# A change to a kernel

A Trainium2 kernel in raw Bass. Each change is traced through the code before it is run; then its result is given, and at the end why.

## The inputs

From the reference program:

~~~python
kernel_name = 'mk_gnn_resnorm_d4_gnn_r8_66ef4c'
~~~

The reference program's inputs, by name, type and shape:

~~~text
x: float32 [6250, 128]
src: int32 [100000]
dst: int32 [100000]
edge_type_32: int32 [100000]
edge_weight: float32 [100000]
L0_gnn_W_lin: float32 [128, 128]
L0_gnn_b_lin: float32 [128]
L0_gnn_W_att: float32 [256, 4]
L0_gnn_b_att: float32 [4]
L1_gnn_W1: float32 [128, 128]
L1_gnn_b1: float32 [128]
L1_gnn_W2: float32 [128, 128]
L1_gnn_b2: float32 [128]
L2_gnn_W_r: float32 [32, 128, 128]
L2_gnn_Wq_w: float32 [128, 128]
L2_gnn_Wq_b: float32 [128]
L2_gnn_Wk_w: float32 [384, 128]
L2_gnn_Wk_b: float32 [128]
L2_gnn_rule_emb: float32 [100, 128]
L2_gnn_bias: float32 [128]
L2_gnn_ln_gamma: float32 [128]
L2_gnn_ln_beta: float32 [128]
L2_gnn_rule_ids: int32 [4]
L3_gnn_W: float32 [128, 128]
L3_gnn_a_src: float32 [128]
L3_gnn_a_dst: float32 [128]
L3_gnn_bias: float32 [128]
~~~

## The kernel

This version passes the check below. Parts that the changes do not touch are left out, as marked.

~~~python
from contextlib import ExitStack
import concourse.bass as bass
from concourse import mybir
P = 128
D = 128
N_NODES = 6250
N_EDGES = 100000
HEADS = 4
TYPES = 32
RULES = 4
NB = 50
NP = P * NB
# ... lines 13 to 18 left out
KRING = 6
# ... lines 20 to 32 left out
QROW = D + TYPES + RULES
# ... lines 34 to 40 left out
    def __init__(self, nc, name):
        self.nc, self.name, self.ctx, self.sems = nc, name, ExitStack(), []
# ... lines 43 to 50 left out
    def sb(self, name, shape, dt=F32):
        return self.ctx.enter_context(self.nc.sbuf_tensor(f"{self.name}_{name}", shape, dt))
    def ps(self, name, shape, dt=F32):
        return self.ctx.enter_context(self.nc.psum_tensor(f"{self.name}_{name}", shape, dt))
    def sem(self, name):
        self.sems.append(self.nc.alloc_semaphore(f"{self.name}_{name}"))
        return self.sems[-1]
# ... lines 58 to 61 left out
    return nc.Fori(0, count, engines=(e,), head_slot={e: 0})
def hold(eng, sem, value):
    eng.wait_ge(sem, value)
    eng.nop(nofuse=True)
class Chain:
    def __init__(self, eng, sem):
        self.eng, self.sem, self.n, self.step, self.per, self.k = eng, sem, 0, None, 0, 0
# ... lines 69 to 89 left out
def bc_mid(ap, n):
    return ap.unsqueeze(1).to_broadcast([ap.shape[0], n, ap.shape[1]])
def bc_last(ap, n):
    return ap.unsqueeze(2).to_broadcast([ap.shape[0], ap.shape[1], n])
# ... lines 94 to 126 left out
    def __init__(self, nc, s, g, keys, pay=None):
# ... lines 128 to 133 left out
            self.copied = s.sem("copied")
# ... lines 135 to 137 left out
        self.turns = len(self.steps) - self.stages
        self.result = len(self.steps) % 2
        self.per = 5 if pay else 2
        self.late = 2 if pay else 0
# ... lines 142 to 237 left out
    def __init__(self, nc, s, g, name, raw, turns):
        self.nc, self.g, self.raw, self.turns = nc, g, raw, turns
        self.hi, self.lo = s.sb(name + "hib", [P, NC], BF16), s.sb(name + "lob", [P, NC], BF16)
        self.oh, self.ol = s.sb(name + "oh", [P, RING2, P, TALLY], BF16), s.sb(name + "ol", [P, RING2, NB, TALLY], BF16)
        self.table = s.ps(name + "tally", [P, NB])
        self.offered, self.tallied, self.counted = s.sem(name + "offered"), s.sem(name + "tallied"), s.sem(name + "counted")
        self.batches = NC // TALLY
# ... lines 245 to 279 left out
def sort_by_source(nc, g, a, wide, keys, rows, sjn, raw, count_src, count_dst, src_s, at_dst):
    W8 = D + 2 * HEADS
    groups = [list(range(b, min(b + 3, NB))) for b in range(0, NB, 3)]
    with Space(nc, "sa") as s:
# ... lines 284 to 291 left out
        xT = s.sb("xT", [P, 2, 3, P])
# ... lines 293 to 297 left out
        hi, lo = s.sb("hi", [P, NC]), s.sb("lo", [P, NC])
        tallies = [Tally(nc, s, g, name, raw[:, k], net.turns) for k, name in enumerate(("s", "t"))]
        ready, io, vs, filled = s.sem("ready"), s.sem("io"), s.sem("vs"), s.sem("filled")
        edges, plain, nodes, weights, other, padded = (s.sem(n) for n in ("edges", "plain", "nodes", "weights", "other", "padded"))
# ... lines 302 to 306 left out
        with s.block() as block:
# ... lines 308 to 357 left out
            def _(pe):
# ... lines 359 to 385 left out
                def count(t_):
# ... lines 387 to 467 left out
def sort_by_target(nc, g, a, wide, keys, pay, counts, starts, at_dst, sjn, sj, got, rows, orders, sent):
    with Space(nc, "sd") as s:
        tmp = s.sb("tmp", [P, WIDE], I32)
        back = s.sb("back", [P, NC], I32)
        part = s.sb("part", [P, NC], I32)
        nothing, rowed = s.sb("nothing", [1, W3]), s.sem("rowed")
# ... lines 474 to 476 left out
        hi, lo = s.sb("hi", [P, NC]), s.sb("lo", [P, NC])
# ... lines 478 to 481 left out
        numbered, placed = s.sem("numbered"), s.sem("placed")
        with s.block() as block:
# ... lines 484 to 490 left out
            def _(eng):
# ... lines 492 to 501 left out
                def place(t):
# ... lines 503 to 550 left out
class Order:
    def __init__(self, s, name, by_strand=False):
# ... lines 553 to 561 left out
WIDTH, RING, ACCS = 16, 6, 2
BATCHES = [(lo, lo + WIDTH) for lo in range(0, NC - WIDTH, WIDTH)] + [(NC - WIDTH, NC - WIDTH // 2), (NC - WIDTH // 2, NC)]
class Aside:
# ... lines 565 to 568 left out
    def on_vector(self, eng, chain, k):
        pass
# ... lines 571 to 574 left out
    def on_tensor(self, pe, k):
        pass
def halved(hot):
    return [hot[:, 0:NB // 2], hot[:, NB // 2:NB]]
class Picks:
    def __init__(self, nc, s, g, nodes, hot, columns):
        self.nc, self.g, self.nodes, self.hot, self.columns = nc, g, nodes, hot, columns
        self.count, self.parts, at = len(columns), [], 0
        for piece in hot:
            self.parts.append((at, min(at + piece.shape[1], NB)))
            at += piece.shape[1]
        self.base, self.names = s.sb("pbase", [P, 1]), s.sb("pnames", [P, NB])
        self.code, self.found = s.ps("pcode", [P, P]), s.ps("pfound", [P, nodes.shape[2]])
        self.coded, self.hotted, self.summed, self.placed = (s.sem("p" + n) for n in ("coded", "hotted", "summed", "placed"))
    def start(self, chain):
        v = self.nc.vector
        chain(v.tensor_scalar(self.base[:], self.g.part[:], float(NB), None, ALU.mult))
        chain(v.tensor_scalar(self.names[:], self.g.iota[:, 0:NB], self.base[:, 0:1], None, ALU.add))
    def on_vector(self, eng, k):
# ... lines 594 to 597 left out
        for i, (lo, hi) in enumerate(self.parts):
# ... lines 599 to 602 left out
    def landed(self, eng, k):
        if k < self.count:
            eng.wait_ge(self.placed, k + 1)
    def name(self, k):
        j = self.columns[k]
        self.nc.tensor.matmul(self.code[:], self.g.src[:, j:j + 1].to_broadcast([P, P]), self.g.ident[:],
                              start=True, stop=True).then_inc(self.coded, 1)
    def on_tensor(self, pe, k):
# ... lines 611 to 617 left out
        for i, (lo, hi) in enumerate(self.parts):
# ... lines 619 to 631 left out
def sum_messages(nc, name, g, order, table, prefix, width, weigh, aside, spot):
    with Space(nc, name) as s:
# ... lines 634 to 636 left out
        acc = s.sb("acc", [P, ACCS, WIDTH, wide])
        idx = s.sb("idx", [P, NC], I32)
        aside.psum(s)
        ys, us, es, weighed, summed = s.sem("ys"), s.sem("us"), s.sem("es"), s.sem("weighed"), s.sem("summed")
        indexed = s.sem("indexed")
        got = [s.sem(f"got{r}") for r in range(RING)]
        stored = [s.sem(f"sto{r}") for r in range(ACCS)]
        w = weigh(nc, s, us, es, weighed, order, rows, msg, acc)
        picks = Picks(nc, s, g, *spot, [hi - 1 for lo, hi in BATCHES if hi - lo == WIDTH])
        def landed(k):
            return 16 * sum(BATCHES[m][1] - BATCHES[m][0] - (m < picks.count) for m in range(k % RING, k + 1, RING))
# ... lines 648 to 651 left out
        with s.block() as block:
            @block.vector
            def _(eng):
# ... lines 655 to 661 left out
                for k, (lo, hi) in enumerate(BATCHES):
# ... lines 663 to 672 left out
                    for u in range(hi - lo):
                        if lo + u:
                            eng.wait_ge(summed, lo + u)
                        v.scalar_tensor_tensor(acc[:, c, u, 0:D], sum_before(k, u)[:, 0:D], w.factor(k, lo, u), msg[:, u],
                                               ALU.mult, ALU.add).then_inc(summed, 1)
                eng.wait_ge(summed, NC)
# ... lines 679 to 693 left out
            def _(pool):
                pool.wait_ge(indexed, 1)
                for k, (lo, hi) in enumerate(BATCHES):
# ... lines 697 to 699 left out
                    for u in range(hi - lo - (k < picks.count)):
                        nc.gpsimd.indirect_dma_start(out=rows[:, k % RING, u, :], out_offset=None, in_=table,
                                                     in_offset=bass.IndirectOffsetOnAxis(ap=idx[:, lo + u:lo + u + 1], axis=0)).then_inc(got[k % RING], 16)
            @block.sync
            def _(sp):
                out = prefix[0:EP].rearrange("(p j) f -> p (j f)", j=NC)
                for k, (lo, hi) in enumerate(BATCHES):
                    sp.wait_ge(summed, hi)
                    sp.dma_start(out[:, lo * wide:hi * wide], acc[:, k % ACCS, 0:hi - lo].rearrange("p u f -> p (u f)")).then_inc(stored[k % ACCS], 16)
                for r in range(ACCS):
                    sp.wait_ge(stored[r], 16 * len(range(r, len(BATCHES), ACCS)))
class Online3:
    wide = D + 2
    def __init__(self, sd, ends):
        self.sd, self.ends = sd, ends
# ... lines 715 to 717 left out
        self.nc, self.us, self.es, self.acc = nc, us, es, acc
        self.rows, self.msg, self.v, self.order, self.weighed = rows, msg, nc.vector, order, weighed
# ... lines 720 to 725 left out
    def start(self, chain):
        v = self.v
        chain.add(v.memset(self.most[:, 0:1], -BIG))
        chain(v.tensor_scalar(self.gap[:], self.order.keep[:], BIG, -BIG, ALU.mult, ALU.add))
    def factor(self, k, lo, u):
        return self.x[:, k % 2, u:u + 1]
    def weigh(self, eng, chain, k, lo, hi, before):
# ... lines 733 to 743 left out
        v.tensor_tensor(self.msg[:, 0:n], rows[:, :, 0:D], bc_last(share, D), ALU.mult).then_inc(self.weighed, 1)
# ... lines 745 to 750 left out
STRANDS = 4
STRIDE = NC // STRANDS
ABREAST = WIDTH // STRANDS
TURNS = [(lo, lo + ABREAST) for lo in range(0, STRIDE - ABREAST, ABREAST)] + [(STRIDE - ABREAST, STRIDE - ABREAST // 2), (STRIDE - ABREAST // 2, STRIDE)]
def strands(ap, lo, hi):
    return ap.rearrange("p (c j) -> p c j", c=STRANDS)[:, :, lo:hi]
def by_step(ap):
# ... lines 758 to 768 stand in the diff
        ys, us, es, weighed, summed = s.sem("ys"), s.sem("us"), s.sem("es"), s.sem("weighed"), s.sem("summed")
        indexed = s.sem("indexed")
        got = [s.sem(f"got{r}") for r in range(RING)]
        stored = [s.sem(f"sto{r}") for r in range(ACCS)]
        w = weigh(nc, s, us, es, weighed, rows, msg)
        full = sum(hi - lo == ABREAST for lo, hi in TURNS)
        picks = Picks(nc, s, g, *spot, [(STRANDS - 1) * STRIDE + TURNS[k][1] - 1 for k in range(full)]) if spot else None
        def picked(k):
            return 1 if picks and k < picks.count else 0
        def landed(k):
            return 16 * sum(STRANDS * (TURNS[m][1] - TURNS[m][0]) - picked(m) for m in range(k % RING, k + 1, RING))
        def sums(k):
            lo, hi = TURNS[k]
            return by_strand(acc[:, k % ACCS, 0:STRANDS * (hi - lo)])
        with s.block() as block:
            @block.vector
            def _(eng):
                v = nc.vector
                chain = Chain(eng, ys)
                aside.indices(v, chain, g, idx).then_inc(indexed, 1)
                chain.add(v.memset(acc[:, ACCS - 1], 0.0))
# ... lines 790 to 794 left out
                for k, (lo, hi) in enumerate(TURNS):
# ... lines 796 to 798 left out
                    eng.wait_ge(got[k % RING], landed(k))
                    if picks:
                        picks.landed(eng, k)
                    if k >= ACCS:
                        eng.wait_ge(stored[k % ACCS], 16 * sum(b - a for a, b in TURNS[k % ACCS:k:ACCS]))
                    if lo:
                        eng.wait_ge(summed, lo)
                    w.weigh(eng, chain, k, lo, hi)
                    for u in range(hi - lo):
                        if lo + u:
                            eng.wait_ge(summed, lo + u)
                        here = sums(k)[:, :, u]
                        chain(v.tensor_tensor(kept[:], last, bc_last(keep[:, lo + u], D), ALU.mult))
                        v.tensor_tensor(here, kept[:], by_strand(msg[:, 0:STRANDS * (hi - lo)])[:, :, u], ALU.add).then_inc(summed, 1)
                        last = here
                eng.wait_ge(summed, STRIDE)
# ... lines 815 to 831 left out
            def _(pool):
                pool.wait_ge(indexed, 1)
                for k, (lo, hi) in enumerate(TURNS):
# ... lines 835 to 837 left out
                    for u in range(hi - lo):
                        for c in range(STRANDS):
# ... lines 840 to 842 left out
                            nc.gpsimd.indirect_dma_start(out=rows[:, k % RING, c * (hi - lo) + u, :], out_offset=None, in_=table,
                                                         in_offset=bass.IndirectOffsetOnAxis(ap=idx[:, j:j + 1], axis=0)).then_inc(got[k % RING], 16)
# ... lines 845 to 853 left out
class Weighed:
    def on_scalar(self, act, k, n):
        pass
    def __init__(self, weight):
        self.weight = weight
# ... lines 859 to 862 left out
    def weigh(self, eng, chain, k, lo, hi):
# ... lines 864 to 872 left out
class Attended0(Weighed):
    def __init__(self, sj):
        self.sj = sj
# ... lines 876 to 882 left out
    def weigh(self, eng, chain, k, lo, hi):
# ... lines 884 to 892 left out
        def weigh(c):
# ... lines 894 to 902 left out
class StrandEnds:
    def __init__(self, nc, s, g, order):
        self.nc, self.g, self.order = nc, g, order
        self.run, self.lead, self.own = s.sb("srun", [P, NC]), s.sb("slead", [P, STRANDS]), s.sb("sown", [P, STRANDS])
        self.full, self.ps = s.sb("sfull", [P, STRANDS]), s.ps("sps", [P, P, STRANDS])
        self.gone, self.spread = s.sem("sgone"), s.sem("sspread")
    def on_vector(self, eng, chain):
# ... lines 910 to 925 left out
    def on_tensor(self, pe):
        pe.wait_ge(self.gone, 1)
        for c in range(STRANDS):
            mm = self.nc.tensor.matmul(self.ps[:, :, c], self.full[:, c:c + 1].to_broadcast([P, P]), self.g.ident[:], start=True, stop=True)
        mm.then_inc(self.spread, 1)
# ... lines 931 to 947 left out
GROUP = 4
# ... lines 949 to 954 left out
class Completion:
    def __init__(self, nc, s, g, order, prefix, width, ps):
        self.nc, self.g, self.order, self.prefix = nc, g, order, prefix
        self.ps, self.row, self.shifted = ps, s.sb("leadrow", [P, width]), s.sb("shifted", [P, P])
        self.turned, self.moved, self.back = s.sem("cturned"), s.sem("cmoved"), s.sem("cback")
        self.lead, self.fixed, self.sent, self.cleared = s.sem("clead"), s.sem("cfixed"), s.sem("csent"), s.sem("ccleared")
# ... lines 961 to 968 left out
    def on_tensor(self, pe):
        self.nc.tensor.transpose(self.ps[:, 0], self.g.tail[:, 0], self.g.ident[:]).then_inc(self.turned, 1)
        pe.wait_ge(self.moved, 1)
        self.nc.tensor.transpose(self.ps[:, 1], self.shifted[:], self.g.ident[:]).then_inc(self.back, 1)
    def on_vector(self, eng):
        v = self.nc.vector
        v.memset(self.shifted[:, 0:1], 0.0).then_inc(self.cleared, 1)
        eng.wait_ge(self.cleared, 1)
        eng.wait_ge(self.turned, 1)
        v.tensor_tensor_scan(self.shifted[:, 1:P], self.order.full[:, 0:P - 1], self.ps[:, 0, 0:P - 1], 0.0, ALU.mult, ALU.add).then_inc(self.moved, 1)
        eng.wait_ge(self.lead, 16)
        eng.wait_ge(self.back, 1)
        v.scalar_tensor_tensor(self.row[:], self.ps[:, 1], self.order.keep[:, 0:1], self.row[:], ALU.mult, ALU.add).then_inc(self.fixed, 1)
class StrandCompletion:
    def __init__(self, nc, s, g, order, prefix, ps, back):
        self.nc, self.g, self.order, self.prefix = nc, g, order, prefix
        self.ps, self.back, self.row, self.shifted = ps, back, s.sb("leadrow", [P, STRANDS, D]), s.sb("shifted", [P, P, STRANDS])
        self.turned, self.moved, self.returned = s.sem("cturned"), s.sem("cmoved"), s.sem("cback")
        self.lead, self.fixed, self.sent, self.cleared = s.sem("clead"), s.sem("cfixed"), s.sem("csent"), s.sem("ccleared")
# ... lines 988 to 997 left out
    def on_tensor(self, pe):
# ... lines 999 to 1007 left out
    def on_vector(self, eng):
# ... lines 1009 to 1019 left out
class Norm:
    def __init__(self, nc, s, g, name):
        self.nc, self.g = nc, g
        self.m, self.r = s.sb(name + "m", [P, NB]), s.sb(name + "r", [P, NB])
        self.sq = s.sb(name + "sq", [P, GROUP, D])
        self.asked, self.squared, self.rooted = s.sem(name + "asked"), s.sem(name + "squared"), s.sem(name + "rooted")
# ... lines 1026 to 1039 left out
        self.nc.scalar.activation(r, r, ACT.Sqrt, bias=self.g.eps[:], scale=1.0 / D).then_inc(self.rooted, 1)
# ... lines 1041 to 1043 left out
    def apply(self, eng, chain, k, out, y, done, root=None):
# ... lines 1045 to 1054 left out
class Residual0(Aside):
    def __init__(self, nc, s, g, rows, some):
        self.nc, self.g, self.xl, self.some = nc, g, rows[:, :, 0:D], some
        self.none, self.part = s.sb("none", [P, NB]), s.sb("xlpart", [P, GROUP, D])
    def on_vector(self, eng, chain, k):
        v = self.nc.vector
        k -= 20
        if k == -1:
            chain(v.tensor_scalar(self.none[:], self.some[:], -1.0, 1.0, ALU.mult, ALU.add))
        if 0 <= k < len(GROUPS):
            b, n = span(GROUPS[k]), len(GROUPS[k])
            chain(v.tensor_tensor(self.part[:, 0:n], self.xl[:, b], bc_last(self.none[:, b], D), ALU.mult))
            chain(v.tensor_tensor(self.g.x[:, b], self.g.x[:, b], self.part[:, 0:n], ALU.add))
def tail0(nc, g, O):
    with Space(nc, "l0y") as s:
        agg = s.sb("agg", [P, NB, D])
# ... lines 1071 to 1073 left out
        got = [s.sem(f"got{k}") for k in range(len(GROUPS))]
        with s.block() as block:
# ... lines 1076 to 1083 left out
            def _(eng):
# ... lines 1085 to 1087 left out
                for i in range(len(GROUPS) + 1):
                    if i < len(GROUPS):
                        b = span(GROUPS[i])
                        eng.wait_ge(got[i], 16 * len(GROUPS[i]))
# ... lines 1092 to 1101 left out
            def _(sp):
                for group in GROUPS:
                    sp.wait_ge(normed, group[-1] + 1)
                    sp.dma_start(by_nodes(g.table1)[:, span(group)], g.x[:, span(group)]).then_inc(stored, 16)
                sp.wait_ge(stored, 16 * len(GROUPS))
class Tables2(Aside):
    def __init__(self, nc, s, g, a, wr):
        self.nc, self.g, self.a, self.wr = nc, g, a, wr
# ... lines 1110 to 1116 left out
        self.ld, self.got, self.avg, self.m1, self.a1, self.m2, self.a2, self.m3 = (
            s.sem(n) for n in ("ld", "tgot", "avg", "m1", "a1", "m2", "a2", "m3"))
    def psum(self, s):
        bank, n = s.ps("p", [P, 2 * P + 3 * (TYPES + RULES)]), TYPES + RULES
        self.p1, self.p2 = bank[:, 0:2 * P].rearrange("p (k q) -> p k q", k=2), bank[:, 2 * P:2 * P + n]
        self.p3 = bank[:, 2 * P + n:].rearrange("p (k t) -> p k t", k=2)
    def on_scalar(self, act, k):
# ... lines 1124 to 1133 left out
        for dst, src in loads:
            act.dma_start(dst, src).then_inc(self.ld, 16)
    def on_pool(self, pool, k):
        if k == 20:
            pool.wait_ge(self.ld, self.loads)
            self.nc.gpsimd.indirect_dma_start(out=self.rows[:], out_offset=None, in_=self.a["L2_gnn_rule_emb"],
                                              in_offset=bass.IndirectOffsetOnAxis(ap=self.ids[:, 0:1], axis=0)).then_inc(self.got, 16)
    def on_vector(self, eng, chain, k):
# ... lines 1142 to 1150 left out
        if k == 32:
            eng.wait_ge(self.m2, 1)
            v.tensor_scalar(self.krv[:, 0:TYPES], self.p2[:, 0:TYPES], self.kb[:, 0:1], None, ALU.add).then_inc(self.a2, 1)
            v.tensor_copy(self.krv[:, TYPES:TYPES + RULES], self.p2[:, TYPES:TYPES + RULES]).then_inc(self.a2, 1)
        if k == 36:
            eng.wait_ge(self.m3, 1)
            v.tensor_copy(self.wall[:, D:QROW], self.p3[:, 0])
            v.tensor_copy(self.ball[:, D:QROW], self.p3[:, 1])
    def on_tensor(self, pe, k):
        t = self.nc.tensor
        if k == 25:
            pe.wait_ge(self.ld, self.loads)
            pe.wait_ge(self.got, 16)
            t.transpose(self.p1[:, 0, 0:RULES], self.rows[:], self.g.ident[0:RULES, 0:RULES])
            t.transpose(self.p1[:, 1], self.wall[:, 0:D], self.g.ident[:]).then_inc(self.m1, 1)
        if k == 29:
            pe.wait_ge(self.avg, 1)
            pe.wait_ge(self.a1, 2)
            t.matmul(self.p2[:, 0:TYPES], self.wk2[:], self.hr[:], start=True, stop=True)
            t.matmul(self.p2[:, TYPES:TYPES + RULES], self.wk3[:], self.rT[:], start=True, stop=True).then_inc(self.m2, 1)
        if k == 33:
# ... lines 1172 to 1182 stand in the diff
        oT, hT, y = (s.sb(m, [P, 2, GROUP, P]) for m in ("oT", "hT", "y"))
        done = StrandCompletion(nc, s, g, O.dst, g.prefix, ph[:], py[:])
        norm = Norm(nc, s, g, "n")
        vs, added, turned, took, hidden, rectified = (s.sem(m) for m in ("vs", "added", "turned", "took", "hidden", "rectified"))
        out, read, normed, turned2, took2, scored = (s.sem(m) for m in ("out", "read", "normed", "turned2", "took2", "scored"))
        q_ready, k_ready, stored, sent = s.sem("qready"), s.sem("kready"), s.sem("stored"), s.sem("sent")
        got = [s.sem(f"got{k}") for k in range(n)]
        with s.block() as block:
            @block.gpsimd
            def _(pool):
                done.on_pool(pool)
                fetch_groups(nc, g.prefix, O.dst, agg, got)
                for b in range(NB):
                    pool.wait_ge(q_ready, b + 1)
                    nc.gpsimd.indirect_dma_start(out=g.spread_q, out_offset=bass.IndirectOffsetOnAxis(ap=O.dst.start_i[:, b:b + 1], axis=0),
                                                 in_=qn[:, b, :], in_offset=None).then_inc(sent, 16)
                pool.wait_ge(sent, 16 * NB)
            @block.tensor
            def _(pe):
                t = nc.tensor
                def score(j, us):
                    for u in us:
                        if u < len(GROUPS[j]):
# ... lines 1206 to 1209 left out
                            t.matmul(qk[u][:], xT[:, b, :], tab.wall[:], start=True, stop=True).then_inc(scored, 1)
# ... lines 1211 to 1247 left out
            def _(eng):
                v = nc.vector
                chain = Chain(eng, vs)
                def add(i):
                    b = span(GROUPS[i])
                    eng.wait_ge(got[i], 16 * len(GROUPS[i]))
                    v.tensor_tensor(agg[:, b], agg[:, b], g.x[:, b], ALU.add).then_inc(added, 1)
                def keep_q(j, us):
                    for u in us:
                        if u < len(GROUPS[j]):
                            b = GROUPS[j][u]
                            eng.wait_ge(scored, b + 1)
                            v.tensor_tensor(qn[:, b, :], qk[u][:, 0:QROW], tab.ball[:], ALU.add).then_inc(q_ready, 1)
# ... lines 1261 to 1322 left out
class Tables3(Aside):
    def __init__(self, nc, s, g, a):
        self.nc, self.g, self.a = nc, g, a
        self.w, self.wT, self.att = s.sb("w", [P, W3]), s.sb("wT", [P, D]), s.sb("att", [P, 2])
        self.bias2, self.gamma, self.beta, self.bias3 = (s.sb(n, [P, D]) for n in ("bias2", "gamma", "beta", "bias3"))
        self.ld, self.m1, self.a1, self.m2 = (s.sem(n) for n in ("ld", "m1", "a1", "m2"))
        self.loads = 16 * 7
# ... lines 1330 to 1338 left out
        for dst, src in loads:
            act.dma_start(dst, src).then_inc(self.ld, 16)
    def on_vector(self, eng, chain, k):
        v = self.nc.vector
        if k == 24:
            eng.wait_ge(self.ld, self.loads)
            eng.wait_ge(self.m1, 1)
            v.tensor_copy(self.wT[:], self.p[:, 0]).then_inc(self.a1, 1)
        if k == 28:
            eng.wait_ge(self.m2, 1)
            v.tensor_copy(self.w[:, D:W3], self.p[:, 1, 0:2])
    def on_tensor(self, pe, k):
        if k:
            return
        t = self.nc.tensor
        pe.wait_ge(self.ld, self.loads)
        t.transpose(self.p[:, 0], self.w[:, 0:D], self.g.ident[:]).then_inc(self.m1, 1)
        pe.wait_ge(self.a1, 1)
        t.matmul(self.p[:, 1, 0:2], self.wT[:], self.att[:], start=True, stop=True).then_inc(self.m2, 1)
def tail2(nc, g, O, tab, hn, sd):
    n = len(GROUPS)
    with Space(nc, "l2y") as s:
        agg, z = s.sb("agg", [P, NB, D]), s.sb("z", [P, 3, GROUP, D])
        wide, init, first = s.sb("wide", [P, NC, 2]), s.sb("init", [P, W3]), s.sb("first", [P, 1], I32)
        xT = s.sb("xT", [P, 2, GROUP, P])
# ... lines 1364 to 1368 left out
        got = [s.sem(f"got{k}") for k in range(n)]
# ... lines 1370 to 1457 left out
class Completion3(Completion):
    def __init__(self, nc, s, g, order, prefix, ends, ps, rows_ps):
        super().__init__(nc, s, g, order, prefix, W3, ps)
        self.ends, self.rows_ps = ends, rows_ps
        self.pre, self.carry = s.sb("pre", [P, 6, P]), s.sb("carry", [P, 4, P])
        self.top, self.f = s.sb("ctop", [P, 4]), s.sb("cf", [P, 4])
        self.asked, self.made, self.asked2, self.made2, self.vs = (s.sem(n) for n in ("casked", "cmade", "casked2", "cmade2", "cvs"))
    def on_tensor(self, pe):
        t = self.nc.tensor
        for k in range(2):
            t.matmul(self.rows_ps[:, k], self.ends[:, k:k + 1].to_broadcast([P, P]), self.g.ident[:], start=True, stop=True)
        t.transpose(self.ps[:, 0], self.g.tail[:, 0], self.g.ident[:]).then_inc(self.turned, 1)
        pe.wait_ge(self.moved, 1)
        for k in range(3):
            mm = t.transpose(self.ps[:, 1 + k], self.carry[:, k], self.g.ident[:])
        mm.then_inc(self.back, 1)
# ... lines 1474 to 1478 left out
    def on_vector(self, eng):
        v, order, carry, pre, row, top, f = self.nc.vector, self.order, self.carry, self.pre, self.row, self.top, self.f
        chain = Chain(eng, self.vs)
# ... lines 1482 to 1514 left out
class Own3(Aside):
    def __init__(self, nc, s, hn):
        self.nc, self.hn, self.own = nc, hn, s.sb("own", [P, NB])
    def on_vector(self, eng, chain, k):
        if k == 20:
            v, own = self.nc.vector, self.own[:]
            chain(v.tensor_tensor(own, self.hn[:, :, D], self.hn[:, :, D + 1], ALU.add))
            chain(v.scalar_tensor_tensor(own, own, 0.2, own, ALU.mult, ALU.max))
def tail3(nc, g, O, tab, hn, own, ends, out):
    n = len(GROUPS)
    with Space(nc, "l3y") as s:
        agg, hs = s.sb("agg", [P, NB, W3]), s.sb("hs", [P, 2, GROUP, D])
# ... lines 1527 to 1530 left out
        got = [s.sem(f"got{k}") for k in range(n)]
# ... lines 1532 to 1600 left out
class Positions:
    def __init__(self, nc, s, g, name, count, start, off):
        self.nc, self.g, self.count, self.start, self.off = nc, g, count, start, off
        self.upto = s.sb(name + "upto", [P, NB])
        self.tot, self.offd = s.sem(name + "tot"), s.sem(name + "offd")
    def on_vector(self, eng, chain):
        v = self.nc.vector
        v.tensor_tensor_scan(self.upto[:], self.g.ones[:, 0:NB], self.count, 0.0, ALU.mult, ALU.add).then_inc(self.tot, 1)
        eng.wait_ge(self.tot, 1)
        eng.wait_ge(self.offd, 1)
        chain(v.tensor_tensor(self.upto[:], self.upto[:], self.count, ALU.subtract))
        chain(v.tensor_scalar(self.start, self.upto[:], self.off, None, ALU.add))
    def on_tensor(self, pe):
        pe.wait_ge(self.tot, 1)
        self.nc.tensor.matmul(self.off, self.g.after[:], self.upto[:, NB - 1:NB], start=True, stop=True).then_inc(self.offd, 1)
class Marks:
    def __init__(self, nc, s, g, name, key, order):
        self.nc, self.g, self.key, self.order = nc, g, key, order
        self.edge, self.row = s.sb(name + "edge", [P, 2]), s.sb(name + "row", [1, P])
        self.ps, self.nbr = s.ps(name + "ps", [P, 2, P]), s.ps(name + "nbr", [P, 1])
        self.a1, self.a2, self.a3, self.m1, self.m2, self.m3 = (s.sem(name + n) for n in ("a1", "a2", "a3", "m1", "m2", "m3"))
# ... lines 1622 to 1633 left out
    def on_tensor(self, pe):
        t = self.nc.tensor
        pe.wait_ge(self.a1, 1)
        t.matmul(self.ps[0:1, 0], self.edge[:, 0:1], self.g.ident[:], start=True, stop=True).then_inc(self.m1, 1)
        pe.wait_ge(self.a2, 1)
        t.matmul(self.nbr[:], self.row[:], self.g.ones[0:1, 0:1], start=True, stop=True).then_inc(self.m2, 1)
        pe.wait_ge(self.a3, 1)
        t.matmul(self.ps[:, 1], self.edge[:, 1:2].to_broadcast([P, P]), self.g.ident[:], start=True, stop=True).then_inc(self.m3, 1)
# ... lines 1642 to 1674 left out
QUAD, PAIR, MASKS = 4, 2, 8
# ... lines 1676 to 1680 left out
class LookUp:
    def __init__(self, nc, s, g, net, at_dst, sjn, sj, key, hi, lo, hot):
        self.nc, self.g, self.net, self.at_dst, self.sjn, self.sj = nc, g, net, at_dst, sjn, sj
        self.key, self.hi, self.lo = key[:, 0:LOOKED], hi[:, 0:LOOKED], lo[:, 0:LOOKED]
        self.minus = s.sb("lminus", [P, 1])
        self.sq = net.mask[:].rearrange("p t (u q) -> p t u q", u=QUAD)
        self.hot = hot.rearrange("p (t u q) -> p t u q", t=2, u=QUAD)
        self.mask, self.prod = s.sb("lmask", [P, 2, MASKS, NB]), s.sb("lprod", [P, 2, PAIR, NB, HEADS])
        self.cast, self.found = net.turn, net.pturn
        self.dug, self.spread, self.squared, self.marked, self.looked, self.masked, self.picked, self.kept = (
            s.sem("l" + n) for n in ("dug", "spread", "squared", "marked", "looked", "masked", "picked", "kept"))
        self.quads, self.pairs = LOOKED // QUAD, LOOKED // PAIR
# ... lines 1693 to 1698 left out
    def on_tensor(self, pe):
# ... lines 1700 to 1703 left out
        for q in range(self.quads + 1):
# ... lines 1705 to 1711 left out
            if q:
                pe.wait_ge(self.marked, q)
                for m in range(2 * (q - 1), 2 * q):
                    if m >= 2:
                        pe.wait_ge(self.picked, m - 1)
                    found = self.found[m % 2][:].rearrange("p u q -> p (u q)")
# ... lines 1718 to 1734 left out
    def on_vector(self, eng):
        v = self.nc.vector
        eng.wait_ge(self.dug, 2)
        for m in range(self.pairs + 1):
            r, at = m * PAIR // MASKS, m * PAIR % MASKS
            if m < self.pairs:
# ... lines 1741 to 1749 left out
                found = self.found[m % 2][:].rearrange("p u q -> p (u q)").rearrange("p (c x) -> p c x", c=PAIR)[:, :, 0:NB * HEADS]
# ... lines 1751 to 1757 left out
class CarryStats:
    def __init__(self, nc, s, g, order, ends):
        self.nc, self.g, self.order, self.ends = nc, g, order, ends
        bank = s.ps("cbank", [P, 2 * (P + HEADS)])
        self.ps = bank[0:HEADS, 0:2 * P].rearrange("p (t q) -> p t q", t=2)
        self.back = bank[:, 2 * P:].rearrange("p (t w) -> p t w", t=2)
        self.pre, self.carry = s.sb("cpre", [HEADS, 6, P]), s.sb("ccarry", [HEADS, 2, P])
        self.row, self.b4, self.top, self.f = s.sb("crow", [P, 8]), s.sb("cb4", [P, HEADS]), s.sb("ctop", [P, 2, HEADS]), s.sb("cf", [P, 8])
        self.turned, self.asked, self.made, self.moved, self.returned = (s.sem("c" + n) for n in ("turned", "asked", "made", "moved", "returned"))
        self.asked2, self.made2, self.lead, self.fixed, self.sent = (s.sem("c" + n) for n in ("asked2", "made2", "lead", "fixed", "sent"))
# ... lines 1768 to 1775 left out
    def on_tensor(self, pe):
# ... lines 1777 to 1795 left out
    def on_vector(self, eng, chain):
# ... lines 1797 to 1819 left out
def source_softmax(nc, g, O, rows, sj, got, src_s, so, sent, sj_d):
    n = len(GROUPS)
    with Space(nc, "st") as s:
# ... lines 1823 to 1825 left out
        both, x = s.sb("both", [P, NC + 1, 8]), s.sb("x", [P, 2, FETCHED[1], HEADS])
        ends, nodes = s.sb("ends", [P, 8]), s.sb("nodes", [P, NB, 8])
# ... lines 1828 to 1932 left out
def layer0(nc, g, O, rows, sj_d, spare):
    with Space(nc, "l0r") as q:
        hot = [blocks(ap) for ap in spare]
        hot.append(q.sb("hot", [P, NB - sum(h.shape[1] for h in hot), P])[:])
        sum_strands(nc, "l0z", g, O.dst, g.table0, g.prefix, ROW0, Attended0(sj_d[:]), Residual0(nc, q, g, rows, O.dst.some[:]), (rows, hot))
    tail0(nc, g, O)
class Beside(Aside):
    def __init__(self, one, two):
        self.one, self.two = one, two
# ... lines 1942 to 1946 left out
    def on_vector(self, eng, chain, k):
        self.one.on_vector(eng, chain, k)
        self.two.on_vector(eng, chain, k)
# ... lines 1950 to 1955 left out
    def on_tensor(self, pe, k):
        self.one.on_tensor(pe, k)
        self.two.on_tensor(pe, k)
class Attention(Aside):
    def __init__(self, nc, s, g, base, qv, attn):
        self.nc, self.g, self.base, self.qv, self.attn = nc, g, base, qv, attn
# ... lines 1962 to 1974 left out
    def on_vector(self, eng, chain, k):
# ... lines 1976 to 1980 left out
        edge, last, base, qv, most = self.edge, self.last, self.base, self.qv, self.most
        scale = float(D) ** -0.5
# ... lines 1983 to 2019 left out
        for r in range(RULES):
            v.scalar_tensor_tensor(ex[:, r], fwd[:, r], scale, bwd[:, r], ALU.mult, ALU.subtract).then_inc(self.asked, 1)
# ... lines 2022 to 2055 left out
    def on_tensor(self, pe, k):
# ... lines 2057 to 2060 left out
        for k in range(2):
            mm = t.matmul(rows[0:1, k], edge[:, k:k + 1], g.ident[:], start=True, stop=True)
        mm.then_inc(self.turned, 1)
        pe.wait_ge(self.gone, 2)
        for k in range(2):
            mm = t.matmul(cols[:, k, 0:1], self.row[:, k], g.ones[0:1, 0:1], start=True, stop=True)
        mm.then_inc(self.turned, 1)
        pe.wait_ge(self.gone, 3)
        for k in range(2):
            t.matmul(rows[0:1, k], last[:, k, 0:1], g.ident[:], start=True, stop=True)
            mm = t.matmul(rows[:, 2 + k], edge[:, k:k + 1].to_broadcast([P, RULES]), g.ident[:], start=True, stop=True)
        mm.then_inc(self.turned, 1)
        pe.wait_ge(self.gone, 4)
        for k in range(2):
            mm = t.matmul(cols[:, 2 + k, 0:1], self.run[0:1, k], g.ones[0:1, 0:1], start=True, stop=True)
        mm.then_inc(self.turned, 1)
        pe.wait_ge(self.gone, 5)
        for k in range(2):
            mm = t.transpose(rows[:, k], last[:, k], g.ident[:])
        mm.then_inc(self.turned, 1)
        pe.wait_ge(self.gone, 6)
# ... lines 2082 to 2088 stand in the diff
    assert STEPS == NB - 1
    with Space(nc, name) as s:
        krow = s.sb("krow", [P, KRING, n, D])
        zrow = s.sb("zrow", [P, 2, n, QROW])
        begin = s.sb("begin", [P, STRANDS, QROW])
        prod = s.sb("prod", [P, n, D])
        pick = s.sb("pick", [P, n, TYPES])
        part = s.sb("part", [P, 2, n])
        idx = s.sb("idx", [P, NC], I32)
        first = s.sb("first", [P, STRANDS], I32)
        proj = s.sb("proj", [P, TYPES * D])
        bank = [s.ps(f"bank{h}", [P, 2, wide]) for h in range(2)]
        qrow = s.ps("qrow", [P, n, QROW])
        vs, headed, begun, indexed = s.sem("vs"), s.sem("headed"), s.sem("begun"), s.sem("indexed")
# ... lines 2103 to 2108 stand in the diff
            def _(eng):
                v = nc.vector
# ... lines 2111 to 2120 stand in the diff
                        if lo + u:
                            eng.wait_ge(stepped, lo + u)
                        chain(v.tensor_tensor(q[:, :, u], last, bc_last(by_step(order.keep[:])[:, lo + u], QROW), ALU.mult))
                        v.tensor_tensor(q[:, :, u], q[:, :, u], z[:, :, u], ALU.add).then_inc(stepped, 1)
                        last = q[:, :, u]
                    kind = strands(g.type[:], lo, hi)
                    chain(v.tensor_tensor(by_strand(pick[:, 0:n]), g.iota[:, 0:TYPES].unsqueeze(1).unsqueeze(1).to_broadcast([P, STRANDS, hi - lo, TYPES]),
                                          bc_last3(kind, TYPES), ALU.is_equal))
# ... lines 2129 to 2135 stand in the diff
                    v.tensor_tensor(strands(base, lo, hi), part[:, 0, 0:n].rearrange("p (c u) -> p c u", c=STRANDS),
                                    part[:, 1, 0:n].rearrange("p (c u) -> p c u", c=STRANDS), ALU.add).then_inc(used, 1)
                    eng.wait_ge(used, k + 1)
            @block.tensor
            def _(pe):
                for i in range(NB):
                    for k in range(pairs):
                        m = i * pairs + k
                        if m >= 2:
                            pe.wait_ge(copied, m - 1)
                        for b in range(2):
# ... lines 2147 to 2152 stand in the diff
                for i in range(NB):
                    for k in range(pairs):
                        m, h, c = i * pairs + k, k // 2, slice(2 * k * wide, 2 * (k + 1) * wide)
                        if i and k % 2 == 0:
                            act.wait_ge(stored[h], 16 * i)
                        act.wait_ge(multiplied, m + 1)
                        nc.scalar.copy(proj[:, c], bank[m % 2][:].rearrange("p b f -> p (b f)")).then_inc(copied, 1)
                        if k % 2:
# ... lines 2161 to 2166 stand in the diff
            def _(pool):
                pool.wait_ge(headed, 1)
                for c in range(STRANDS):
                    nc.gpsimd.indirect_dma_start(out=begin[:, c, :], out_offset=None, in_=g.table_q,
                                                 in_offset=bass.IndirectOffsetOnAxis(ap=first[:, c:c + 1], axis=0)).then_inc(begun, 16)
                pool.wait_ge(indexed, 1)
                for k, (lo, hi) in enumerate(turns):
                    if k >= KRING:
                        hold(pool, used, k - KRING + 1)
# ... lines 2176 to 2181 stand in the diff
            def _(sp):
                z = g.spread_q[0:EP, :].rearrange("(p c j) w -> p c (j w)", c=STRANDS, j=STRIDE)
                for k, (lo, hi) in enumerate(turns):
                    if k >= 2:
                        sp.wait_ge(stepped, 2 * (k - 1))
                    sp.dma_start(zrow[:, k % 2].rearrange("p (c u) w -> p c (u w)", c=STRANDS),
                                 z[:, :, lo * QROW:hi * QROW]).then_inc(zgot[k % 2], 16)
def layers1_to_3(nc, g, O, a, out):
    with Space(nc, "l3") as t3:
        tab3 = Tables3(nc, t3, g, a)
        with Space(nc, "l2") as s:
# ... lines 2193 to 2204 stand in the diff
                attention = Attention(nc, q, g, base[:], qv[:], attn[:])
                sum_strands(nc, "l2z", g, O.dst, g.proj, g.prefix, D, Weighed(attn[:]), Beside(attention, tab3))
        with Space(nc, "l3h") as s:
            hn, sd = s.sb("hn", [P, NB, W3]), s.sb("sd", [P, NC])
            ends = s.sb("ends", [P, 2])
            hot = s.sb("hot", [P, NB, P])
            tail2(nc, g, O, tab3, hn, sd[:])
            own = Own3(nc, s, hn)
            sum_messages(nc, "l3z", g, O.dst, g.table3, g.prefix3, W3, Online3(sd, ends[:]), own, (hn, halved(hot)))
            tail3(nc, g, O, tab3, hn, own.own, ends, out)
class Shared:
    pass
def kernel_body(nc, a, out, layers=4):
    with Space(nc, "g") as s:
        g, O = Shared(), Shared()
# ... lines 2220 to 2222 left out
        g.spread_q, g.spread_s = dram("spread_q", (EP + NP, QROW)), dram("spread_s", (EP + NP, 4))
# ... lines 2224 to 2226 left out
        g.table0, g.table1 = dram("table0", (NP, ROW0)), dram("table1", (NP, D))
        g.table3 = dram("table3", (NP, W3))
        g.table_q, g.table_k, g.proj = dram("table_q", (NP, QROW)), dram("table_k", (NP, D)), dram("proj", (NP * TYPES, D))
        g.prefix, g.prefix3 = dram("prefix", (EP + 1 + STRANDS * P, D)), dram("prefix3", (EP + 1 + P, W3))
        g.x = s.sb("x", [P, NB, D])
        g.zmat, g.ones, g.iota, g.ident, g.after = (s.sb(n, [P, P]) for n in ("zmat", "ones", "iota", "ident", "after"))
        g.part, g.eps, g.tail, g.signs = s.sb("part", [P, 1]), s.sb("eps", [P, 1]), s.sb("tail", [P, STRANDS, D]), s.sb("signs", [P, 8])
        g.src, g.dst = s.sb("src", [P, NC + 16]), s.sb("dst", [P, NC + 16])
        g.type, g.weight = s.sb("type", [P, NC]), s.sb("weight", [P, NC])
        O.dst = Order(s, "do", True)
        with Space(nc, "first") as f:
# ... lines 2238 to 2241 left out
            got = [f.sem(f"got{c}") for c in range(2)]
# ... lines 2243 to 2278 left out
~~~

## The check

Each version is built for the chip and then run in the instruction-level simulator with its race detector on. The run must end, and the outputs must be finite and agree with the reference within bounds. A version can fail by a data race, a semaphore race, a deadlock, NaN or inf, wrong values, a read of memory that it has not written, or a refusal by the build. The simulator fills memory that was never written with NaN and refuses most reads of bytes that still belong to an earlier tile. The race detector takes semaphore waits and drains, with what follows from them, as order. Queue order serves between TensorE's matmuls and transposes, except in the row-tile case below; on another engine it does not order a compute instruction's write after an earlier compute instruction's read, whatever the distance. It also counts as data races, when nothing orders them, two engines on one PSUM bank and 32-partition quadrant, reads included; two matmuls from different row tiles of one tiling mode into one bank and quadrant; and two Pool instructions in which different Q7 cores both read or both write the same 16 partitions, the cores being counted from each operand's start partition. A wait on an engine's compute instruction covers its earlier compute instructions. Most reads of SBUF or PSUM bytes last written under another tensor's name are refused, padding included.

## Change 1, to the kernel above

~~~diff
--- before.py
+++ after.py
@@ -758,11 +758,11 @@
     return ap.rearrange("p (c j) -> p j c", c=STRANDS)
 def by_strand(ap):
     return ap.rearrange("p (c u) f -> p c u f", c=STRANDS)
-def sum_strands(nc, name, g, order, table, prefix, width, weigh, aside, spot=None):
+def sum_strands(nc, name, g, order, table, prefix, width, weigh, aside, spot=None, acc=None):
     with Space(nc, name) as s:
         rows = s.sb("rows", [P, RING, WIDTH, width])
         msg = s.sb("msg", [P, WIDTH, D])
-        acc = s.sb("acc", [P, ACCS, WIDTH, D])
+        acc = s.sb("acc", [P, ACCS, WIDTH, D])[:] if acc is None else acc
         keep, kept = s.ps("keep", [P, STRIDE, STRANDS]), s.ps("kept", [P, STRANDS, D])
         idx = s.sb("idx", [P, NC], I32)
         aside.psum(s)
@@ -1172,11 +1172,10 @@
             pe.wait_ge(self.a2, 2)
             t.matmul(self.p3[:, 0], self.wqT[:], self.krv[:], start=True, stop=True)
             t.matmul(self.p3[:, 1], self.bqc[:, 0:1].to_broadcast([P, P]), self.krv[:], start=True, stop=True).then_inc(self.m3, 1)
-def tail1(nc, g, O, tab, xT):
+def tail1(nc, g, O, tab, xT, kn):
     n = len(GROUPS)
     with Space(nc, "l1y") as s:
-        agg, qn = s.sb("agg", [P, NB, D]), s.sb("qn", [P, NB, QROW])
-        kn = agg
+        agg, qn = kn, s.sb("qn", [P, NB, QROW])
         tp = [s.ps(f"tp{h}", [P, GROUP, P]) for h in range(2)]
         ph, py = s.ps("ph", [P, GROUP, P]), s.ps("py", [P, GROUP, P])
         qk = [s.ps(f"qk{u}", [P, WALL]) for u in range(GROUP)]
@@ -2082,7 +2081,58 @@
         for k in range(2):
             mm = t.transpose(cols[:, 4 + k], self.run[:, k], g.ident[0:RULES, 0:RULES])
         mm.then_inc(self.turned, 1)
-def scores_and_projections(nc, name, g, order, base, qv, xT, wr):
+class LatePicks:
+    def __init__(self, nc, s, g, nodes, hot, columns, code, found):
+        self.nc, self.g, self.nodes, self.hot, self.columns, self.code, self.found = nc, g, nodes, hot, columns, code, found
+        self.count, self.parts = len(columns), ((0, 17), (17, 34), (34, NB))
+        self.base, self.names = s.sb("pbase", [P, 1]), s.sb("pnames", [P, NB])
+        self.coded, self.squared, self.marked, self.hotted, self.summed, self.placed, self.named = (
+            s.sem("p" + n) for n in ("coded", "squared", "marked", "hotted", "summed", "placed", "named"))
+    def start(self, chain):
+        v = self.nc.vector
+        chain(v.tensor_scalar(self.base[:], self.g.part[:], float(NB), None, ALU.mult))
+        v.tensor_scalar(self.names[:], self.g.iota[:, 0:NB], self.base[:, 0:1], None, ALU.add).then_inc(self.named, 1)
+    def on_vector(self, eng, m):
+        lo, hi = self.parts[2]
+        eng.wait_ge(self.named, 1)
+        eng.wait_ge(self.coded, m + 1)
+        if m:
+            eng.wait_ge(self.summed, 3 * m)
+        self.nc.vector.tensor_tensor(self.hot[:, lo:hi], bc_mid(self.code, hi - lo), bc_last(self.names[:, lo:hi], P), ALU.is_equal).then_inc(self.hotted, 1)
+    def name(self, m):
+        j = self.columns[m]
+        self.nc.tensor.matmul(self.code, self.g.src[:, j:j + 1].to_broadcast([P, P]), self.g.ident[:], start=True, stop=True).then_inc(self.coded, 1)
+    def on_tensor(self, pe):
+        self.name(0)
+        for m in range(self.count):
+            pe.wait_ge(self.marked, 2 * (m + 1))
+            pe.wait_ge(self.hotted, m + 1)
+            if m + 1 < self.count:
+                self.name(m + 1)
+            if m:
+                pe.wait_ge(self.placed, m)
+            for lo, hi in self.parts:
+                for b in range(lo, hi):
+                    mm = self.nc.tensor.matmul(self.found, self.hot[:, b], self.nodes[:, b], start=b == 0, stop=b == NB - 1)
+                mm.then_inc(self.summed, 1)
+    def squares(self, act, m):
+        if m == self.count:
+            return
+        c = self.nc.scalar
+        act.wait_ge(self.named, 1)
+        act.wait_ge(self.coded, m + 1)
+        for i, (lo, hi) in enumerate(self.parts[0:2]):
+            if m:
+                act.wait_ge(self.summed, 3 * (m - 1) + i + 1)
+            for b in range(lo, hi):
+                sq = c.activation(self.hot[:, b], self.code, ACT.Square, bias=self.names[:, b:b + 1], scale=-1.0)
+            sq.then_inc(self.squared, 1)
+            act.wait_ge(self.squared, 2 * m + i + 1)
+            c.activation(self.hot[:, lo:hi], self.hot[:, lo:hi], ACT.Relu, bias=self.g.ones[:, 0:1], scale=-1.0).then_inc(self.marked, 1)
+    def place(self, act, m, slot):
+        act.wait_ge(self.summed, 3 * (m + 1))
+        self.nc.scalar.copy(slot, self.found).then_inc(self.placed, 1)
+def scores_and_projections(nc, name, g, order, base, qv, xT, kn, wr):
     pairs, wide = 4, TYPES * D // 8
     n = 2 * STRANDS
     turns = [(lo, lo + 2) for lo in range(0, STRIDE, 2)]
@@ -2103,6 +2153,10 @@
         stepped, used = s.sem("stepped"), s.sem("used")
         multiplied, copied = s.sem("multiplied"), s.sem("copied")
         stored = [s.sem(f"stored{h}") for h in range(2)]
+        late = range(54, len(turns), 2)
+        picks = LatePicks(nc, s, g, kn, xT, [(STRANDS - 1) * STRIDE + turns[k][1] - 1 for k in late], bank[0][:, 0, 0:P], bank[1][:, 0, 0:P])
+        def landed(k):
+            return 16 * sum(n - (m in late) for m in range(k % KRING, k + 1, KRING))
         got, zgot = [s.sem(f"got{r}") for r in range(KRING)], [s.sem(f"zgot{h}") for h in range(2)]
         with s.block() as block:
             @block.vector
@@ -2111,10 +2165,13 @@
                 chain = Chain(eng, vs)
                 v.tensor_copy(first[:], strands(g.dst[:, 0:NC], 0, 1)[:, :, 0]).then_inc(headed, 1)
                 v.tensor_copy(idx[:], g.src[:, 0:NC]).then_inc(indexed, 1)
+                picks.start(chain)
                 eng.wait_ge(begun, 16 * STRANDS)
                 last = begin[:]
                 for k, (lo, hi) in enumerate(turns):
                     r, h = k % KRING, k % 2
+                    if k + 3 in late:
+                        picks.on_vector(eng, late.index(k + 3))
                     eng.wait_ge(zgot[h], 16 * (k // 2 + 1))
                     q, z = by_strand(qrow[:, 0:n]), by_strand(zrow[:, h, 0:n])
                     for u in range(hi - lo):
@@ -2129,7 +2186,9 @@
                     eng.wait_ge(stepped, hi)
                     chain.add(v.tensor_tensor(pick[:, 0:n], pick[:, 0:n], qrow[:, 0:n, D:D + TYPES], ALU.mult))
                     chain.add(v.tensor_copy(qv.rearrange("p a (c j) -> p c j a", c=STRANDS)[:, :, lo:hi], q[:, :, :, D + TYPES:QROW]))
-                    eng.wait_ge(got[r], 16 * n * (k // KRING + 1))
+                    eng.wait_ge(got[r], landed(k))
+                    if k in late:
+                        eng.wait_ge(picks.placed, late.index(k) + 1)
                     chain(v.tensor_tensor(prod[:, 0:n], krow[:, r, 0:n], qrow[:, :, 0:D], ALU.mult))
                     chain.add(v.tensor_reduce(part[:, 1, 0:n], pick[:, 0:n], AX, ALU.add))
                     chain(v.tensor_reduce(part[:, 0, 0:n], prod[:, 0:n], AX, ALU.add))
@@ -2147,6 +2206,8 @@
                             c = (2 * k + b) * wide
                             mm = nc.tensor.matmul(bank[m % 2][:, b], xT[:, i, :], wr[:, c:c + wide], start=True, stop=True)
                         mm.then_inc(multiplied, 1)
+                pe.wait_ge(copied, NB * pairs)
+                picks.on_tensor(pe)
             @block.scalar
             def _(act):
                 table = g.proj.rearrange("(p b r) f -> p b (r f)", b=NB, r=TYPES)
@@ -2161,6 +2222,11 @@
                             act.wait_ge(copied, m + 1)
                             c = slice(2 * (k - 1) * wide, 2 * (k + 1) * wide)
                             act.dma_start(table[:, i, c], proj[:, c]).then_inc(stored[h], 16)
+                picks.squares(act, 0)
+                for m, k in enumerate(late):
+                    picks.squares(act, m + 1)
+                    act.wait_ge(used, k - KRING + 1)
+                    picks.place(act, m, krow[:, k % KRING, n - 1])
                 for h in range(2):
                     act.wait_ge(stored[h], 16 * NB)
             @block.gpsimd
@@ -2176,6 +2242,8 @@
                     for u in range(hi - lo):
                         for c in range(STRANDS):
                             j = c * STRIDE + lo + u
+                            if k in late and j == picks.columns[late.index(k)]:
+                                continue
                             nc.gpsimd.indirect_dma_start(out=krow[:, k % KRING, c * (hi - lo) + u, :], out_offset=None, in_=g.table_k,
                                                          in_offset=bass.IndirectOffsetOnAxis(ap=idx[:, j:j + 1], axis=0)).then_inc(got[k % KRING], 16)
             @block.sync
@@ -2193,12 +2261,13 @@
             base, qv = s.sb("base", [P, NC]), s.sb("qv", [P, RULES, NC])
             front = Space(nc, "l2o").__enter__()
             xT = front.sb("xT", [P, NB, D])
-            wr = front.sb("wr", [P, TYPES, D])
+            wr, kn = front.sb("wr", [P, TYPES, D]), front.sb("kn", [P, NB, D])
             with Space(nc, "l2a") as q:
                 tab2 = Tables2(nc, q, g, a, wr)
-                sum_strands(nc, "l1z", g, O.dst, g.table1, g.prefix, D, Weighed(g.weight[:]), tab2, (g.x, halved(xT)))
-                tail1(nc, g, O, tab2, xT)
-            scores_and_projections(nc, "l2s", g, O.dst, base, qv, xT, wr[:].rearrange("p r o -> p (r o)"))
+                sum_strands(nc, "l1z", g, O.dst, g.table1, g.prefix, D, Weighed(g.weight[:]), tab2, (g.x, halved(xT)),
+                            kn[:, 0:ACCS * WIDTH].rearrange("p (c u) f -> p c u f", c=ACCS))
+                tail1(nc, g, O, tab2, xT, kn)
+            scores_and_projections(nc, "l2s", g, O.dst, base, qv, xT, kn, wr[:].rearrange("p r o -> p (r o)"))
             front.__exit__(None, None, None)
             attn = s.sb("attn", [P, NC])
             with Space(nc, "l2b") as q:
~~~

### Trace

1. The hunks, in order.
- `sum_strands`: optional `acc`, passed in from outside.
- `tail1`: `agg` becomes the caller's `kn` [P, NB, D].
- New class `LatePicks`: SBUF `pbase`, `pnames`; semaphores `coded`, `squared`, `marked`, `hotted`, `summed`, `placed`, `named`; `hot` = `xT`, `nodes` = `kn`.
- `late = range(54, len(turns), 2)`; `code` = `bank[0][:, 0, 0:P]`, `found` = `bank[1][:, 0, 0:P]`; new `landed`.
- Vector: `picks.start`, and `picks.on_vector` three turns ahead.
- Vector: `got[r]` waits on `landed(k)`; new wait on `placed`.
- Tensor: `wait_ge(copied, 200)`, then `picks.on_tensor`.
- Scalar: `squares`, a wait on `used`, `place` into `krow[:, k % 6, 7]`.
- Pool: skips one gather on late turns.
- Caller: `kn` allocated in `front`; blocks 0:32 serve as `acc` (ACCS * WIDTH = 32 ≤ 50).

2. Sizes. `assert STEPS == NB - 1` is printed; `NC` itself is in omitted lines. 100000 / 128 = 781.25, and a multiple of 16 above it is 784 = 49 × 16, which agrees with STEPS = 49. Then STRIDE = 196, `turns` has 98 entries, and `late` = 54, 56, …, 96, 22 picks. `wide` = 32 × 128 / 8 = 512, so each `bank[h]` is [P, 2, 512] fp32, two PSUM banks. `code` is the first 128 columns of the first bank of `bank[0]`, partitions 0 to 127; `found` lies in the first bank of `bank[1]`.

3. Gather count. On late turn k the skipped column is `3 * STRIDE + hi - 1`, that is c = 3, u = 1, slot 3 × 2 + 1 = 7 = n − 1, the slot `place` fills. For k = 54, r = 0: m = 0, 6, …, 54 is ten turns with one skip, so `landed` = 16 × 79. For k = 96, r = 0: 17 turns, with late ones 54, 60, …, 96, eight skips, 16 × 128. Pool issues exactly those counts, and `hold(pool, used, k - KRING + 1)` keeps one turn per ring semaphore in flight. The counts agree.

4. Can `code`, `found` or `xT` be overwritten while the projection loop uses them? `name(0)` follows `pe.wait_ge(copied, NB * pairs)` = 200, the last ScalarE copy out of both banks. Writers of `hot` wait on `coded ≥ 1`. `name(0)` is queued after all matmuls that read `xT`, and a wait on an engine's compute instruction covers its earlier compute instructions. That wait on `coded` closes the hand-over.

5. Who reads `code` for pick m? Two engines do.
- VectorE: `tensor_tensor(self.hot[:, lo:hi], bc_mid(self.code, hi - lo), ...)`, after waits on `named`, `coded ≥ m + 1`, `summed ≥ 3 * m`.
- ScalarE: `c.activation(self.hot[:, b], self.code, ACT.Square, ...)` for b = 0 to 33, after waits on `named`, `coded ≥ m + 1`, `summed ≥ 3 * (m - 1) + i + 1`, and `squared` between parts.

Both read the same PSUM bank on all four quadrants. The Trainium skill, "PSUM — Partial Sum Buffer", states that any two of the three engines on one bank and quadrant collide, a ScalarE read against a VectorE read included. The check counts this as a data race. Does anything order the two readers?

6. Pick m = 0. VectorE reads at the top of turn k = 51. Its waits up to that point are `named` (its own), `coded ≥ 1` (TensorE), `zgot`, `got`, `begun` (DMAs from SP and Pool, which wait on Vector semaphores), and its own `stepped`, `used` and chain. `coded ≥ 1` carries `copied ≥ 200`, which covers ScalarE up to the last projection copy only; the squares come after that copy. So the squares are not ordered before the Vector read.
In the other direction, `squares(act, 0)` waits on `named ≥ 1`, which covers Vector only up to `start`, and on `coded ≥ 1`, which TensorE raises before it has waited on `hotted`. The first ScalarE wait on `used` is `act.wait_ge(used, 49)`, which stands after `squares(act, 1)` and covers turns up to 48 only, not turn 51. `marked` and `hotted` are waited on by TensorE alone. No wait joins the two reads, so the pair is unordered on every schedule.

7. Later picks. For m = 1, Vector at k = 53 waits `coded ≥ 2`, `summed ≥ 3`; these carry `marked ≥ 2`, the ScalarE work of pick 0 only. ScalarE waits `coded ≥ 2`, `summed ≥ 1` and `≥ 2`, which carry `hotted ≥ 1` only. For m = 21, Vector at k = 93 has last waited `placed ≥ 20` (k = 92 is index 19), and `place(19)` follows `squares(20)`, not `squares(21)`; `summed ≥ 63` carries `placed ≥ 20` as well. The same unordered pair recurs to the last pick.

8. Remaining PSUM and SBUF orders.
- `name(m + 1)` overwrites `code` after `marked ≥ 2(m + 1)` and `hotted ≥ m + 1`; the Relu behind `marked` follows the squares, so both readers are done.
- `found`: the group with `start=b == 0` waits `placed ≥ m`; `place` waits `summed ≥ 3(m + 1)`. Ordered in both directions.
- `name(m + 1)` has `start=True` in another bank, so the written-bits of `found` are untouched.
- `hot` rewrites wait on the `summed` value of the part that last read them.
- `krow` slot 7: `place` waits `used ≥ k - 5`, the end of turn k − 6, the slot's last reader.

9. Deadlock? Pick 0: Vector raises `hotted` = 1 at k = 51; TensorE queues `name(1)` and the sums; ScalarE runs `squares(1)`, needing `coded ≥ 2`, `summed ≥ 2`, both raised without `placed`; then `used ≥ 49`, already met; `place(0)` raises `placed` = 1 for k = 54. At k = 53 Vector needs `summed ≥ 3`, available. At the end `squares(22)` returns at once. No cycle forms.

10. Values and operands. `names` = 50p + b, matching the `(p b)` node layout of `g.proj`. Relu(1 − (names − code)²) is 1 for equal integers and 0 otherwise, provided Square gives at least 1 at a difference of 1; the Trainium skill, "ScalarE: Activation LUTs", gives square a 1 ULP budget. The Vector op has one PSUM input, and the pointer bias sits in SBUF; both are legal. Whether `tail1` leaves all 50 blocks of `kn` equal to `table_k` depends on omitted lines.

11. `kn` as `acc` and `agg`. The bytes stay under one tensor name; `memset(acc[:, ACCS - 1])` and the sums write before reading, and SP's waits on `stored` lie in omitted lines. Space: `front` gains 25600 bytes; `l1z` loses 16384 and `l1y` loses 25600; `l2s` holds 25600 more than before plus about 200. The totals cannot be formed, since several allocations are left out.

12. Weighing. The fault of steps 5 to 7 follows from printed lines alone and holds on every schedule: ScalarE and VectorE read the bank holding `code` with no order between them, first at pick 0 (turn 51). An SBUF refusal at build would come earlier but is only possible, not shown. The forecast is a PSUM bank conflict, reported as a data race.

Verdict before the run: it fails with a data race (chance of passing: 5 in 100).

### Result

The version failed with a data race.

~~~text
PsumBankConflict: PSUM bank conflict (core 0): Activation READ(l2s_bank0) and the earlier DVE READ(l2s_bank0) both use PSUM bank 0, partitions 0-31, and nothing orders them: the earlier instruction is DVE instruction #4167 and engine Activation is only synchronized with DVE instructions through #3605.
Prior Instruction I-27296 : DVE TensorTensor wait:S[l2s_pcoded]>=1 out=[dt.float32@l2o_xT_set+4352:[[6400, 128], [1, 2048]]] in=[dt.float32@l2s_bank0_set:[[1024, 128], [0, 16], [1, 128]], dt.float32@l2s_pnames_set+34:[[50, 128], [1, 16], [0, 128]]] op=AluOpType.is_equal  update:S[l2s_photted]++1
Current Instruction I-30927 : ACT Activation wait:S[l2s_pcoded]>=1 out=[dt.float32@l2o_xT_set:[[6400, 128], [1, 128]]] in=[dt.float32@l2s_bank0_set:[[1024, 128], [1, 128]], dt.float32@l2s_pnames_set:[[50, 128], [1, 1]], -1, 0] func=ActivationFunctionType.Square 
~~~

## Trying a fix

Steps 5 and 6 found it: ScalarE's `Square` I-30927 and VectorE's `is_equal` I-27296 both read `code` in PSUM bank 0 after `l2s_pcoded` 1; Activation knows DVE only through #3605, not #4167. Each reader needs its own bank, which `bank[0]` already holds.

~~~diff
--- before.py
+++ after.py
@@ -2099,8 +2099,10 @@
         if m:
             eng.wait_ge(self.summed, 3 * m)
-        self.nc.vector.tensor_tensor(self.hot[:, lo:hi], bc_mid(self.code, hi - lo), bc_last(self.names[:, lo:hi], P), ALU.is_equal).then_inc(self.hotted, 1)
+        self.nc.vector.tensor_tensor(self.hot[:, lo:hi], bc_mid(self.code[:, 0], hi - lo), bc_last(self.names[:, lo:hi], P), ALU.is_equal).then_inc(self.hotted, 1)
     def name(self, m):
         j = self.columns[m]
-        self.nc.tensor.matmul(self.code, self.g.src[:, j:j + 1].to_broadcast([P, P]), self.g.ident[:], start=True, stop=True).then_inc(self.coded, 1)
+        for h in range(2):
+            mm = self.nc.tensor.matmul(self.code[:, h], self.g.src[:, j:j + 1].to_broadcast([P, P]), self.g.ident[:], start=True, stop=True)
+        mm.then_inc(self.coded, 1)
     def on_tensor(self, pe):
         self.name(0)
@@ -2126,5 +2128,5 @@
                 act.wait_ge(self.summed, 3 * (m - 1) + i + 1)
             for b in range(lo, hi):
-                sq = c.activation(self.hot[:, b], self.code, ACT.Square, bias=self.names[:, b:b + 1], scale=-1.0)
+                sq = c.activation(self.hot[:, b], self.code[:, 1], ACT.Square, bias=self.names[:, b:b + 1], scale=-1.0)
             sq.then_inc(self.squared, 1)
             act.wait_ge(self.squared, 2 * m + i + 1)
@@ -2155,5 +2157,5 @@
         stored = [s.sem(f"stored{h}") for h in range(2)]
         late = range(54, len(turns), 2)
-        picks = LatePicks(nc, s, g, kn, xT, [(STRANDS - 1) * STRIDE + turns[k][1] - 1 for k in late], bank[0][:, 0, 0:P], bank[1][:, 0, 0:P])
+        picks = LatePicks(nc, s, g, kn, xT, [(STRANDS - 1) * STRIDE + turns[k][1] - 1 for k in late], bank[0][:, :, 0:P], bank[1][:, 0, 0:P])
         def landed(k):
             return 16 * sum(n - (m in late) for m in range(k % KRING, k + 1, KRING))
~~~

VectorE now reads bank 0 and ScalarE bank 1. Both matmuls of `name(m + 1)` follow `marked` and `hotted`, and the increment on the second covers the first. No allocation or semaphore count changes, and `found` stays in another bank. The remaining risk is a later fault that the first run never reached, such as wrong values in `kn`, whose filling rests on omitted lines; the printed orders speak for a pass. Chance of passing: 88 in 100.

The patched version passed the check.

The run confirms that two banks for `code` remove the conflict and that no further fault shows in the simulator; the patched version was not run on a chip. It cures the fault: each engine reads its own copy and no wait is added, so the two reads may still overlap. It adds one `matmul` per pick and puts the second bank of `bank[0]` to use. Separate banks are not the only remedy: an order between the two reads would also satisfy the rule. The doubt about `kn` rested on left-out lines; the pass answers it for the checked inputs.

## Why change 1 failed

The rule is the check's: two engines on one PSUM bank and quadrant need an order, reads included. Before the change, in the printed lines, ScalarE alone read `bank[0]`, and `copied` ordered TensorE's rewrites.

A run on a chip would be harmed whenever the reads overlap: the Trainium skill, "PSUM — Partial Sum Buffer", reports status 1004 and mostly wrong data for colliding readers. At pick 0 one semaphore, `coded`, can release both engines, so overlap is possible (not run).

The trace in hindsight. Steps 5 and 6 decided it: they listed both readers' waits and placed the first conflict at pick 0, as the message shows. Step 2 inferred `NC` = 784, whose definition is in left-out lines; the k = 96 count of step 3 and the m = 21 case of step 7 rest on it. Steps 10 and 11 left `kn`'s contents after `tail1`, the waits on `stored` and the SBUF total open. The version was built and ran, which settles space; the patched version changes only the `code` lines, so its pass settles the contents of `kn` for the checked inputs, and the counts, the waits on `stored` and step 9's deadlock question in the simulator. The trace named no second fault, and the last run shows none.

To carry over. When work on a matmul result is split between ScalarE and VectorE, check whether both access the same PSUM bank and quadrant, at whatever columns, and, if so, whether waits or drains, directly or through another engine, order the two accesses; a shared wait on the producer alone orders neither against the other.
